# A change to a kernel

A Trainium2 kernel in raw Bass. Each change is traced through the code before it is run; then its result is given, and at the end why.

## The inputs

From the reference program:

~~~python
kernel_name = 'mk_decoder_preln_d1_seqx_r8_756cb6'
~~~

The reference program's inputs, by name, type and shape:

~~~text
x: float32 [4, 256, 256]
ctx_1024: float32 [4, 256, 128]
L0_attn_Wq: float32 [256, 2048]
L0_attn_Wk: float32 [256, 2048]
L0_attn_Wv: float32 [256, 2048]
L0_attn_Wb: float32 [256, 16]
L0_attn_bb: float32 [16]
L0_attn_Wg: float32 [256, 2048]
L0_attn_Wo: float32 [2048, 256]
L0_attn_qconv_w: float32 [2048, 4]
L0_attn_qconv_b: float32 [2048]
L0_attn_kconv_w: float32 [2048, 4]
L0_attn_kconv_b: float32 [2048]
L0_attn_qn_w: float32 [128]
L0_attn_qn_b: float32 [128]
L0_attn_kn_w: float32 [128]
L0_attn_kn_b: float32 [128]
L0_xattn_Wq: float32 [128, 128]
L0_xattn_bq: float32 [128]
L0_xattn_Wk: float32 [128, 128]
L0_xattn_bk: float32 [128]
L0_ffn_gate_weight: float32 [16, 256]
L0_ffn_e_score_correction_bias: float32 [16]
L0_ffn_gate_w: float32 [16, 128, 256]
L0_ffn_up_w: float32 [16, 128, 256]
L0_ffn_down_w: float32 [16, 256, 128]
L0_ffn_sh_gate_w: float32 [256, 256]
L0_ffn_sh_up_w: float32 [256, 256]
L0_ffn_sh_down_w: float32 [256, 256]
~~~

## The kernel

This version passes the check below. Parts that the changes do not touch are left out, as marked.

~~~python
from contextlib import ExitStack
import concourse.bass as bass
from concourse import mybir
F32 = mybir.dt.float32
F32R = mybir.dt.float32r
I32 = mybir.dt.int32
ALU = mybir.AluOpType
ACT = mybir.ActivationFunctionType
AX = mybir.AxisListType
P = 128
B, L, D = 4, 256, 256
T = B * L
TT = T // P
KT = D // P
N = 512
NCH = T // N
BPC = N // L
H = 16
G = 4
NG = H // G
TAPS = 4
PRM = TAPS + 3
DW = L + P
E_ROUTED, E_SHARED = 16, 2
E_ALL = E_ROUTED + E_SHARED
EG = 4
EPG = E_ROUTED // EG
TOPK_GROUP, TOP_K = 2, 4
ROUTED_SCALE = 2.5
EPS = 1e-5
RSQRT_SEED = 1597463007.0
VERY_NEGATIVE = -3.0e38
C_HEAD = B + NCH
C_GROUP = G * C_HEAD + TT + TT // 2
def c_scores(g, k):
    return TT + C_GROUP * g + C_HEAD * k
def c_outputs(g, k):
    return c_scores(g, k) + B
def c_values(g):
    return TT + C_GROUP * g + C_HEAD * G
def c_project(g):
    return c_values(g) + TT
def head(g, k):
    if isinstance(g, int):
        n = G * g + k
        return n // G, n % G
    return g, k
def units(g, k, per, more=0):
    return g * (G * per) + (k * per + more)
def uses(g, k, ring):
    return g * (G // ring) + (k // ring + 1)
class Steps:
    def __init__(self, eng, sem, body=0):
        self.eng, self.sem, self.n, self.g, self.body = eng, sem, 0, 0, body
    def did(self, ins):
        ins.then_inc(self.sem, 1)
        self.n += 1
        return self.n
    def after(self, n):
        if self.n and n:
            self.eng.wait_ge(self.sem, self.g * self.body + n)
    def enter(self, g):
        self.g, self.start = g, self.n
    def leave(self, rounds):
        assert self.n - self.start == self.body, (self.n - self.start, self.body)
        self.g, self.n = 0, self.n + self.body * (rounds - 1)
def decoder_layer(nc, x_in, ctx_in, xw_in, xb_in, wb_in, bb_in, wh_in, prm_in, wv_in, wo_in,
                  rw_in, rb_in, we_in, ident_in, tie_in, out):
    obet_rows = nc.dram_tensor("obet_rows", [H, B * DW], F32).ap()
    route_rows = nc.dram_tensor("route_rows", [E_ROUTED, T], F32).ap()
    ctx = ExitStack()
    with ctx:
        def sb(name, cols, dt=F32, parts=P):
            return ctx.enter_context(nc.sbuf_tensor(name, [parts, cols], dt))
        def sem(name):
            return ctx.enter_context(nc.semaphore(name))
# ... lines 77 to 137 left out
        bank = [ctx.enter_context(nc.psum_tensor(f"bank{i}", [P, N], F32)) for i in range(8)]
        a_ring, t_ring, c_ring = bank[0:2], bank[2:6], bank[6:8]
# ... lines 140 to 148 left out
        t_full, t_drained = sem("t_full"), sem("t_drained")
        c_full, c_drained = sem("c_full"), sem("c_drained")
        w_hi_ready, w_lo_ready = sem("w_hi_ready"), sem("w_lo_ready")
        wv_hi_ready, wv_lo_ready = sem("wv_hi_ready"), sem("wv_lo_ready")
# ... lines 153 to 175 left out
        def _(sp):
# ... lines 177 to 186 left out
            def load_weights(g, k):
                s = k % 2
                if not (isinstance(g, int) and G * g + k < 2):
                    sp.wait_ge(w_hi_ready, units(g, k, 1, -1))
                    sp.wait_ge(w_lo_ready, units(g, k, 1, -1))
                n = G * g + k
                sp.dma_start(w_raw[:, s * 3 * D:(s + 1) * 3 * D],
                             wh_in[bass.ds(n, 1), :, :].rearrange("a p c -> (a p) c")).then_inc(ld_w[s], 16)
            def load_params(g, k):
                s = k % G
                if not (isinstance(g, int) and G * g + k < G):
                    sp.wait_ge(t_drained, units(g, k - G + 1, 16 // 2))
                n = G * g + k
                sp.dma_start(prm[:, s * 2 * PRM:(s + 1) * 2 * PRM],
                             prm_in[bass.ds(n, 1), :, :].rearrange("a p c -> (a p) c")).then_inc(ld_prm[s], 16)
            def load_obet(g, k):
                s = k % 2
                if not (isinstance(g, int) and G * g + k < 2):
                    sp.wait_ge(decay_ready, units(g, k, 1, -1))
                n = G * g + k
                sp.dma_start(obet[:, s * B * DW:(s + 1) * B * DW],
                             obet_rows[bass.ds(n, 1), :].broadcast_to([P, B * DW])).then_inc(ld_obet[s], 16)
            for n in range(2):
                load_weights(0, n)
            for n in range(G):
                load_params(0, n)
            load_weights(0, 2)
            sp.wait_ge(obet_ready, 2)
            sp.dma_start(obet_rows, obetT).then_inc(ld["obet_rows"], 16)
            sp.wait_ge(ld["obet_rows"], 16)
            for n in range(2):
                load_obet(0, n)
            def step(g, k):
                n = G * g + k if isinstance(g, int) else None
                if n is None or n + 3 < H:
                    load_weights(g, k + 3)
                if n is None or n + 4 < H:
                    load_params(g, k + 4)
                if n is None or n + 2 < H:
                    load_obet(g, k + 2)
                if k == 1 and (n is None or g < NG - 1):
                    sp.wait_ge(wv_hi_ready, g + 1)
                    sp.wait_ge(wv_lo_ready, g + 1)
                    sp.dma_start(wv_raw[:, :], wv_in[bass.ds(g + 1, 1), :, :].rearrange("a p c -> (a p) c")
                                 ).then_inc(ld["wv"], 16)
            with sp.Fori(0, NG - 1) as g:
                for k in range(G):
                    step(g, k)
                sp.wait_ge(c_full, c_project(g) + TT // 2)
                sp.dma_start(wo[:, :], wo_in[bass.ds(g + 1, 1), :, :].rearrange("a p c -> (a p) c")
                             ).then_inc(ld["wo"], 16)
            for k in range(G):
                step(NG - 1, k)
            def load_expert(e):
                sp.dma_start(w_raw[:, (e_slot := e[1]) * 3 * D:(e_slot + 1) * 3 * D],
                             we_in[bass.ds(e[0], 1), :, :].rearrange("a p c -> (a p) c")
                             ).then_inc(ld_we[e_slot], 16)
            for s in range(2):
                sp.wait_ge(w_hi_ready, H)
                sp.wait_ge(w_lo_ready, H)
                load_expert((s, s))
            sp.wait_ge(decay_ready, H)
            sp.dma_start(rw, rw_in).then_inc(ld["router"], 16)
            sp.dma_start(rb, rb_in.broadcast_to([P, E_ROUTED])).then_inc(ld["router"], 16)
# ... lines 251 to 257 left out
            def load_route(e, s, before):
                sp.wait_ge(e_weighted, before)
                sp.dma_start(wbc[:, s * T:(s + 1) * T],
                             route_rows[bass.ds(e, 1), :].broadcast_to([P, T])).then_inc(ld_route[s], 16)
# ... lines 262 to 274 left out
        def _(pool):
            def split_low(g, k):
                s = k % 2
                pool.wait_ge(w_hi_ready, units(g, k, 1, 1))
                if not (isinstance(g, int) and G * g + k < 2):
                    pool.wait_ge(a_full, units(g, k - 1, 6))
                w = slice(s * 3 * D, (s + 1) * 3 * D)
                nc.gpsimd.tensor_tensor(w_lo[:, w], w_raw[:, w], w_hi[:, w].bitcast(F32),
                                        ALU.subtract).then_inc(w_lo_ready, 1)
            def split_values(g):
                pool.wait_ge(wv_hi_ready, g + 1)
                nc.gpsimd.tensor_tensor(wv_lo[:, :], wv_raw[:, :], wv_hi[:, :].bitcast(F32),
                                        ALU.subtract).then_inc(wv_lo_ready, 1)
            def last_tap(g, k):
                for u in range(2 * NCH):
                    pool.wait_ge(taps_done, units(g, k, 4, u + 1))
                    y = conv[:, u * N:(u + 1) * N].rearrange("p (b t) -> p b t", b=BPC)[:, :, TAPS - 1:L]
                    r = tap0[:, u * N:(u + 1) * N].rearrange("p (b t) -> p b t", b=BPC)[:, :, 0:L - TAPS + 1]
                    nc.gpsimd.tensor_tensor(y, r, y, ALU.add).then_inc(conv_done, 1)
            split_low(0, 0)
            split_values(0)
            split_low(0, 1)
            last_tap(0, 0)
            split_low(0, 2)
            last_tap(0, 1)
            def step(g, k):
                n = G * g + k if isinstance(g, int) else None
                if n is None or n + 3 < H:
                    split_low(*head(g, k + 3))
                if n is None or n + 2 < H:
                    last_tap(*head(g, k + 2))
                if k == 1 and (n is None or g < NG - 1):
                    pool.wait_ge(c_full, c_values(g - 1) + TT if not isinstance(g, int) or g else TT)
                    split_values(g + 1)
            with pool.Fori(0, NG - 1) as g:
                for k in range(G):
                    step(g, k)
            for k in range(G):
                step(NG - 1, k)
            def expert_low(n, s):
                w = slice(s * 3 * D, (s + 1) * 3 * D)
                pool.wait_ge(w_hi_ready, n + H)
                nc.gpsimd.tensor_tensor(w_lo[:, w], w_raw[:, w], w_hi[:, w].bitcast(F32),
                                        ALU.subtract).then_inc(w_lo_ready, 1)
            def weigh(n, s, first):
                for c in range(NCH):
                    pool.wait_ge(u_prod, (n - 1) * NCH + c + 1)
                    if not first:
                        pool.wait_ge(e_hi, (n - 2) * NCH + c + 1)
                        pool.wait_ge(e_lo, (n - 2) * NCH + c + 1)
                    cc = slice(c * N, (c + 1) * N)
                    nc.gpsimd.tensor_tensor(act_w[:, cc], prod[:, cc], wbc[:, s * T + c * N:s * T + (c + 1) * N],
                                            ALU.mult).then_inc(e_weighted, 1)
            pool.wait_ge(c_drained, c_values(NG - 1) + TT // 2)
            nc.gpsimd.memset(wbc, 1.0).then_inc(ones_ready, 1)
            pool.wait_ge(ones_ready, 1)
            expert_low(1, 0)
            expert_low(2, 1)
            weigh(1, 0, True)
            weigh(2, 1, False)
            with pool.Fori(0, E_ROUTED // 2) as r:
                for s in range(2):
                    pool.wait_ge(e_down, r * 2 + (1 + s))
                    expert_low(r * 2 + (3 + s), s)
                    pool.wait_ge(ld_route[s], r * 16 + 16)
                    weigh(r * 2 + (3 + s), s, False)
        @block.scalar
        def _(act):
            def stream_norm(i, split):
                act.wait_ge(ln_rstd, i + 1)
                for t in range(TT):
                    nc.scalar.activation(x_norm[:, t * D:(t + 1) * D], x[:, t * D:(t + 1) * D],
                                         ACT.Identity, scale=rstd[:, t:t + 1],
                                         bias=nmr[:, t:t + 1]).then_inc(ln_norm, 1)
                for u in range(KT * NCH):
                    act.wait_ge(ln_full, i * KT * NCH + u + 1)
                    nc.scalar.activation(xT[:, u * N:(u + 1) * N], bank[u][:, :],
                                         ACT.Copy).then_inc(ln_copied, 1)
# ... lines 353 to 369 left out
            def high(g, k):
                s = k % 2
                w = slice(s * 3 * D, (s + 1) * 3 * D)
                act.wait_ge(ld_w[s], uses(g, k, 2) * 16)
                if not (isinstance(g, int) and G * g + k < 2):
                    act.wait_ge(a_full, units(g, k - 1, 6))
                nc.scalar.activation(w_hi[:, w], w_raw[:, w], ACT.Copy).then_inc(w_hi_ready, 1)
            def high_values(g):
                act.wait_ge(ld["wv"], g * 16 + 16)
                nc.scalar.activation(wv_hi[:, :], wv_raw[:, :], ACT.Copy).then_inc(wv_hi_ready, 1)
            def raw_qk(g, k):
                act.wait_ge(ld_prm[k % G], uses(g, k, G) * 16)
                for u in range(2 * NCH):
                    act.wait_ge(a_full, units(g, k, 6, u + 1))
                    if not (isinstance(g, int) and G * g + k < 1):
                        act.wait_ge(conv_done, units(g, k - 1, 4, u + 1))
                    o = (k % G) * 2 * PRM + (u // NCH) * PRM
                    nc.scalar.activation(raw[:, u * N:(u + 1) * N], a_ring[u % 2][:, :], ACT.Copy)
                    nc.scalar.activation(tap0[:, u * N:(u + 1) * N], a_ring[u % 2][:, :], ACT.Copy,
                                         scale=prm[:, o:o + 1]).then_inc(a_drained, 1)
            def gates(g, k):
                for c in range(NCH):
                    act.wait_ge(a_full, units(g, k, 6, 4 + c + 1))
                    if not (isinstance(g, int) and G * g + k < G):
                        gg, kk = head(g, k - G)
                        act.wait_ge(c_drained, c_outputs(gg, kk) + NCH)
                    nc.scalar.activation(gate[:, (k % G) * T + c * N:(k % G) * T + (c + 1) * N],
                                         a_ring[c % 2][:, :], ACT.Silu).then_inc(a_drained, 1)
            def silu(g, k, part):
                for u in (2 * part, 2 * part + 1):
                    act.wait_ge(conv_done, units(g, k, 4, u + 1))
                    c = conv[:, u * N:(u + 1) * N]
                    nc.scalar.activation(c, c, ACT.Silu).then_inc(silu_done, 1)
            def normalise(g, k):
                act.wait_ge(rstd_ready, units(g, k, 1, 1))
                for u in range(2 * NCH):
                    act.wait_ge(t_full, units(g, k, 8, u + 1))
                    if not (isinstance(g, int) and G * g + k < 1):
                        act.wait_ge(t_full, units(g, k - 1, 8, 4 + u + 1))
                    for i in range(G):
                        t = u * G + i
                        ins = nc.scalar.activation(tok[:, t * P:(t + 1) * P], t_ring[u][:, i * P:(i + 1) * P],
                                                   ACT.Identity, scale=rstd[:, t:t + 1], bias=nmr[:, t:t + 1])
                    ins.then_inc(t_drained, 1)
            def affine(g, k):
                for u in range(2 * NCH):
                    o = (k % G) * 2 * PRM + (u // NCH) * PRM + TAPS + 1
                    act.wait_ge(t_full, units(g, k, 8, 4 + u + 1))
                    if not (isinstance(g, int) and G * g + k < 1):
                        gg, kk = head(g, k - 1) if isinstance(g, int) else (g, k - 1)
                        act.wait_ge(c_full, c_scores(gg, kk) + B)
                    nc.scalar.activation(qk[:, u * N:(u + 1) * N], t_ring[u][:, :], ACT.Identity,
                                         scale=prm[:, o:o + 1], bias=prm[:, o + 1:o + 2]).then_inc(t_drained, 1)
            high(0, 0)
            high_values(0)
            high(0, 1)
            raw_qk(0, 0)
            gates(0, 0)
            silu(0, 0, 0)
            silu(0, 0, 1)
            high(0, 2)
            raw_qk(0, 1)
            gates(0, 1)
            normalise(0, 0)
            silu(0, 1, 0)
            def step(g, k):
                n = G * g + k if isinstance(g, int) else None
                affine(g, k)
                if n is None or n + 1 < H:
                    silu(*head(g, k + 1), 1)
                if n is None or n + 2 < H:
                    raw_qk(*head(g, k + 2))
                if n is None or n + 3 < H:
                    high(*head(g, k + 3))
                if n is None or n + 1 < H:
                    normalise(*head(g, k + 1))
                if n is None or n + 2 < H:
                    gates(*head(g, k + 2))
                    silu(*head(g, k + 2), 0)
                if k == 1 and (n is None or g < NG - 1):
                    act.wait_ge(c_full, c_values(g - 1) + TT if not isinstance(g, int) or g else TT)
                    high_values(g + 1)
            with act.Fori(0, NG - 1) as g:
                for k in range(G):
                    step(g, k)
            for k in range(G):
                step(NG - 1, k)
            def expert_high(n, s, wait_down):
                w = slice(s * 3 * D, (s + 1) * 3 * D)
                act.wait_ge(ld_we[s], wait_down * 16 + 16 if not isinstance(wait_down, int) else 16 * (wait_down + 1))
                nc.scalar.activation(w_hi[:, w], w_raw[:, w], ACT.Copy).then_inc(w_hi_ready, 1)
            def gate_silu(n, first):
                for c in range(NCH):
                    act.wait_ge(e_full, (n - 1) * 4 + 2 * c + 1)
                    if not first:
                        act.wait_ge(u_prod, (n - 2) * NCH + c + 1)
                    cc = slice(c * N, (c + 1) * N)
                    nc.scalar.activation(silu_g[:, cc], e_ring[2 * c][:, :], ACT.Silu).then_inc(g_silu, 1)
            def act_high(n, first):
                for c in range(NCH):
                    act.wait_ge(e_weighted, (n - 1) * NCH + c + 1)
                    if not first:
                        act.wait_ge(e_down, n - 1)
                    cc = slice(c * N, (c + 1) * N)
                    nc.scalar.activation(act_hi[:, cc], act_w[:, cc], ACT.Copy).then_inc(e_hi, 1)
# ... lines 475 to 486 left out
            for c in range(NCH):
                act.wait_ge(r_tr_full, c + 1)
                nc.scalar.activation(routeT[:, c * N:(c + 1) * N], y_acc[2 + c][0:E_ROUTED, :] if False else bank[c][0:E_ROUTED, :],
                                     ACT.Copy).then_inc(r_tr_ready, 1)
            with act.Fori(0, E_ROUTED // 2) as r:
# ... lines 492 to 497 left out
        def _(dve):
            steps = Steps(dve, dve_step, body=G * 23)
            def norm_factors(tiles, width):
# ... lines 501 to 503 left out
                dif = steps.did(nc.vector.tensor_tensor(s_dif[:, c], me, mo, ALU.subtract))
                nc.vector.tensor_tensor(s_sum[:, c], me, mo, ALU.add)
                nc.vector.tensor_tensor(s_var[:, c], m2e, m2o, ALU.add)
                steps.after(dif)
                a = steps.did(nc.vector.tensor_tensor(s_t[:, c], s_dif[:, c], s_dif[:, c], ALU.mult))
                steps.after(a)
                a = steps.did(nc.vector.scalar_tensor_tensor(
                    out=s_var[:, c], in0=s_t[:, c], scalar=width / 4.0, in1=s_var[:, c],
                    op0=ALU.mult, op1=ALU.add))
                steps.after(a)
                a = steps.did(nc.vector.tensor_scalar(s_var[:, c], s_var[:, c], 1.0 / width, EPS,
                                                      ALU.mult, ALU.add))
                steps.after(a)
                a = steps.did(nc.vector.tensor_scalar(
                    s_y[:, c].bitcast(I32), s_var[:, c].bitcast(I32), -0.5, RSQRT_SEED,
                    ALU.mult, ALU.add))
                for i in range(3):
                    steps.after(a)
# ... lines 522 to 535 left out
            def stream_stats():
                for t in range(TT):
                    ins = nc.vector.bn_stats(stats[:, 6 * t:6 * t + 6], x[:, t * D:(t + 1) * D])
                steps.after(steps.did(ins))
                norm_factors(TT, D).then_inc(ln_rstd, 1)
            def stream_split(i, n):
                for u in range(KT * NCH):
                    uu = slice(u * N, (u + 1) * N)
                    dve.wait_ge(ln_copied, i * KT * NCH + u + 1)
                    a = steps.did(nc.vector.tensor_copy(xT_hi[:, uu], xT[:, uu]))
                    steps.after(a)
                    nc.vector.tensor_tensor(xT_lo[:, uu], xT[:, uu], xT_hi[:, uu].bitcast(F32),
                                            ALU.subtract).then_inc(ln_split, 1)
# ... lines 549 to 577 left out
            nc.vector.tensor_scalar(ob[:, :, 1:L], bt[:, :, 1:L], -1.0, 1.0, ALU.mult,
                                    ALU.add).then_inc(obet_ready, 1)
            nc.vector.tensor_scalar(ob[:, :, L + 1:DW], bt[:, :, P + 1:L], -1.0, 1.0, ALU.mult,
                                    ALU.add).then_inc(obet_ready, 1)
            dve.wait_ge(b_tok_full, 1)
            nc.vector.tensor_copy(beta_tok[:, :], bank[2][:, 0:TT * H]).then_inc(b_tok_ready, 1)
            dve.wait_ge(b_tok_ready, 1)
            bt_v = beta_tok[:, :].rearrange("p (t h) -> p t h", t=TT)
            def scale_values(g, first):
                for t in range(TT):
                    at = t if first else c_values(g) + t
                    dve.wait_ge(c_full, at + 1)
                    gg = 0 if first else g + 1
                    nc.vector.tensor_tensor(
                        values[:, t * N:(t + 1) * N].rearrange("p (h c) -> p h c", h=G),
                        c_ring[t % 2][:, :].rearrange("p (h c) -> p h c", h=G),
                        bt_v[:, t, bass.ds(gg * G, G)].unsqueeze(2).broadcast_to([P, G, P]),
                        ALU.mult).then_inc(c_drained, 1)
            def head_decay(g, k):
                s = k % 2
                dve.wait_ge(ld_obet[s], uses(g, k, 2) * 16)
                if not (isinstance(g, int) and G * g + k < 1):
                    gg, kk = head(g, k - 1) if isinstance(g, int) else (g, k - 1)
                    dve.wait_ge(c_drained, c_scores(gg, kk) + B)
                nc.vector.tensor_tensor_scan(decay[:, :], obet[:, s * B * DW:(s + 1) * B * DW],
                                             dmask[:, :], 0.0, ALU.mult, ALU.add).then_inc(decay_ready, 1)
            def head_stats(g, k, part):
                for u in (2 * part, 2 * part + 1):
                    dve.wait_ge(t_full, units(g, k, 8, u + 1))
                    for i in range(G):
                        t = u * G + i
                        ins = nc.vector.bn_stats(stats[:, 6 * t:6 * t + 6], t_ring[u][:, i * P:(i + 1) * P])
                if part == 0:
                    return
                steps.after(steps.did(ins))
                if not (isinstance(g, int) and G * g + k < 1):
                    dve.wait_ge(t_drained, units(g, k - 1, 8, 4))
            def head_factors():
                norm_factors(2 * TT, P).then_inc(rstd_ready, 1)
            def taps(g, k, part):
                o = (k % G) * 2 * PRM + part * PRM
                if part == 0:
                    dve.wait_ge(ld_prm[k % G], uses(g, k, G) * 16)
                made = []
                for u in (2 * part, 2 * part + 1):
                    dve.wait_ge(a_drained, units(g, k, 6, u + 1))
                    if not (isinstance(g, int) and G * g + k < 1):
                        dve.wait_ge(t_full, units(g, k - 1, 8, u + 1))
                    made.append(steps.did(nc.vector.tensor_scalar(
                        conv[:, u * N:(u + 1) * N], raw[:, u * N:(u + 1) * N],
                        prm[:, o + 3:o + 4], prm[:, o + 4:o + 5], ALU.mult, ALU.add)))
                for back in (1, 2):
                    for i, u in enumerate((2 * part, 2 * part + 1)):
                        y = conv[:, u * N:(u + 1) * N].rearrange("p (b t) -> p b t", b=BPC)[:, :, back:L]
                        r = raw[:, u * N:(u + 1) * N].rearrange("p (b t) -> p b t", b=BPC)[:, :, 0:L - back]
                        steps.after(made[i])
                        ins = nc.vector.scalar_tensor_tensor(
                            out=y, in0=r, scalar=prm[:, o + 3 - back:o + 4 - back], in1=y,
                            op0=ALU.mult, op1=ALU.add)
                        if back == 2:
                            ins.then_inc(taps_done, 1)
                        else:
                            made[i] = steps.did(ins)
            def decayed(g, k, part):
                dve.wait_ge(decay_ready, units(g, k, 1, 1))
                for b in (2 * part, 2 * part + 1):
                    dve.wait_ge(c_full, c_scores(g, k) + (b + 1))
                    bb_ = slice(b * DW, (b + 1) * DW)
                    nc.vector.tensor_tensor(probs[:, bb_], c_ring[b % 2][:, 0:DW], decay[:, bb_],
                                            ALU.mult).then_inc(c_drained, 1)
            def gated_out(g, k):
                if not (isinstance(g, int) and g < 1):
                    dve.wait_ge(c_full, c_project(g - 1) + TT // 2)
                dve.wait_ge(a_drained, units(g, k, 6, 6))
                for c in range(NCH):
                    dve.wait_ge(c_full, c_outputs(g, k) + (c + 1))
                    nc.vector.tensor_tensor(gated[:, k * T + c * N:k * T + (c + 1) * N], c_ring[c % 2][:, :],
                                            gate[:, k * T + c * N:k * T + (c + 1) * N],
                                            ALU.mult).then_inc(c_drained, 1)
            def add_projection(g):
                for u in range(TT // 2):
                    dve.wait_ge(c_full, c_project(g) + (u + 1))
                    xs = x[:, u * N:(u + 1) * N]
                    nc.vector.tensor_tensor(xs, c_ring[u % 2][:, :], xs, ALU.add).then_inc(c_drained, 1)
            taps(0, 0, 0)
            taps(0, 0, 1)
            scale_values(0, True)
            head_decay(0, 0)
            head_stats(0, 0, 0)
            head_stats(0, 0, 1)
            head_factors()
            taps(0, 1, 0)
            taps(0, 1, 1)
            def step(g, k):
                n = G * g + k if isinstance(g, int) else None
                if n is None or n + 1 < H:
                    head_stats(*head(g, k + 1), 0)
                    head_stats(*head(g, k + 1), 1)
                    head_factors()
                decayed(g, k, 0)
                decayed(g, k, 1)
                if n is None or n + 2 < H:
                    taps(*head(g, k + 2), 0)
                    taps(*head(g, k + 2), 1)
                gated_out(g, k)
                if n is None or n + 1 < H:
                    head_decay(*head(g, k + 1))
                if k == G - 1:
                    if n is None or g < NG - 1:
                        scale_values(g, False)
                        add_projection(g)
                    else:
                        for u in range(TT // 2):
                            dve.wait_ge(c_full, c_values(g) + (u + 1))
                            xs = x[:, u * N:(u + 1) * N]
                            nc.vector.tensor_tensor(xs, c_ring[u % 2][:, :], xs, ALU.add).then_inc(c_drained, 1)
            dve.wait_ge(c_drained, TT)
            with dve.Fori(0, NG - 1) as g:
                steps.enter(g)
                for k in range(G):
                    step(g, k)
            steps.leave(NG - 1)
            for k in range(G):
                step(NG - 1, k)
            dve.wait_ge(c_drained, c_values(NG - 1) + TT // 2)
            stream_stats()
            for u in range(TT // 2):
                dve.wait_ge(x_mix_full, u + 1)
                xs = x[:, u * N:(u + 1) * N]
                nc.vector.tensor_tensor(xs, bank[4 + u][:, :], xs, ALU.add).then_inc(x_mixed, 1)
            dve.wait_ge(x_mixed, TT // 2)
            stream_stats()
            stream_split(2, 1)
            def u_times(n, first):
                for c in range(NCH):
                    dve.wait_ge(e_full, (n - 1) * 4 + 2 * c + 2)
                    dve.wait_ge(g_silu, (n - 1) * NCH + c + 1)
                    if not first:
                        dve.wait_ge(e_weighted, (n - 2) * NCH + c + 1)
                    cc = slice(c * N, (c + 1) * N)
                    nc.vector.tensor_tensor(prod[:, cc], e_ring[2 * c + 1][:, :], silu_g[:, cc],
                                            ALU.mult).then_inc(u_prod, 1)
            def act_low(n, first):
                for c in range(NCH):
                    dve.wait_ge(e_hi, (n - 1) * NCH + c + 1)
                    cc = slice(c * N, (c + 1) * N)
                    nc.vector.tensor_tensor(act_lo[:, cc], act_w[:, cc], act_hi[:, cc].bitcast(F32),
                                            ALU.subtract).then_inc(e_lo, 1)
# ... lines 726 to 731 left out
            def op(ins):
                steps.after(steps.did(ins))
            op(nc.vector.tensor_tensor(sc3, score.rearrange("p (t e) -> p t e", t=TT),
                                       rb.unsqueeze(1).broadcast_to([P, TT, E_ROUTED]), ALU.add))
            c4 = choice.rearrange("p (q e) -> p e q", e=EPG)
            hi1, lo1, hi2, lo2, top, sec = (gpair[:, i * 32:(i + 1) * 32] for i in range(6))
# ... lines 738 to 744 left out
            op(nc.vector.tensor_tensor(sec, sec, lo1, ALU.max))
            op(nc.vector.tensor_tensor(top, top, sec, ALU.add))
            def ranks(dst, src, n, tri):
                v = src.rearrange("p (t e) -> p t e", t=TT)
                other = v.unsqueeze(2).broadcast_to([P, TT, n, n])
                own = v.unsqueeze(3).broadcast_to([P, TT, n, n])
                a = cmp_a[:, 0:TT * n * n].rearrange("p (t e f) -> p t e f", t=TT, e=n)
                b = cmp_b[:, 0:TT * n * n].rearrange("p (t e f) -> p t e f", t=TT, e=n)
                mask = tri.rearrange("p (e f) -> p e f", e=n).unsqueeze(1).broadcast_to([P, TT, n, n])
                op(nc.vector.tensor_tensor(b, other, own, ALU.is_equal))
                op(nc.vector.tensor_tensor(b, b, mask, ALU.mult))
                op(nc.vector.tensor_tensor(a, other, own, ALU.is_gt))
                op(nc.vector.tensor_tensor(a, a, b, ALU.add))
                op(nc.vector.tensor_reduce(dst.rearrange("p (t e) -> p t e", t=TT), a, op=ALU.add, axis=AX.X))
            ranks(gmask, top, EG, tie[:, E_ROUTED * E_ROUTED:])
            op(nc.vector.tensor_scalar(gmask, gmask, TOPK_GROUP - 0.5, None, ALU.is_lt))
            gm4 = gmask.unsqueeze(2).broadcast_to([P, TT * EG, EPG])
            m4 = masked.rearrange("p (q e) -> p q e", e=EPG)
            op(nc.vector.tensor_tensor(m4, choice.rearrange("p (q e) -> p q e", e=EPG), gm4, ALU.mult))
            op(nc.vector.tensor_scalar(gmask, gmask, -VERY_NEGATIVE, VERY_NEGATIVE, ALU.mult, ALU.add))
            op(nc.vector.tensor_tensor(m4, m4, gm4, ALU.add))
            ranks(rank, masked, E_ROUTED, tie[:, 0:E_ROUTED * E_ROUTED])
# ... lines 767 to 782 left out
            for u in range(TT // 2):
                dve.wait_ge(y_full, u + 1)
                xs = x[:, u * N:(u + 1) * N]
                nc.vector.tensor_tensor(xs, y_acc[u][:, :], xs, ALU.add).then_inc(y_added, 1)
        @block.tensor
        def _(pe):
            def mm(o, l, r, start, stop):
                return nc.tensor.matmul(o, l, r, start=start, stop=stop)
            def mm3(o, l_hi, l_lo, r_hi, r_lo, start, stop, loose=False):
                nc.tensor.matmul(o, l_hi, r_lo, start=start, stop=False, skip_group_check=loose)
                nc.tensor.matmul(o, l_lo, r_hi, start=False, stop=False, skip_group_check=loose)
                return nc.tensor.matmul(o, l_hi, r_hi, start=False, stop=stop, skip_group_check=loose)
            def stream_transpose(i):
                for u in range(KT * NCH):
                    kt, c = divmod(u, NCH)
                    for j in range(G):
                        t = c * G + j
                        pe.wait_ge(ln_norm, i * TT + t + 1)
                        ins = nc.tensor.transpose(bank[u][:, j * P:(j + 1) * P],
                                                  x_norm[:, t * D + kt * P:t * D + (kt + 1) * P], ident[:, :])
                    ins.then_inc(ln_full, 1)
# ... lines 804 to 837 left out
            def xs_(t_, kt, a, b):
                return t_[:, kt * T + a:kt * T + b]
            def values_of(g, first):
                pe.wait_ge(wv_lo_ready, 1 if first else g + 2)
                for t in range(TT):
                    at = t if first else c_values(g) + t
                    if not first or t >= 2:
                        pe.wait_ge(c_drained, at - 1)
                    for kt in range(KT):
                        w = slice(kt * N, (kt + 1) * N)
                        ins = mm3(c_ring[t % 2][:, :], xs_(xT_hi, kt, t * P, (t + 1) * P),
                                  xs_(xT_lo, kt, t * P, (t + 1) * P), wv_hi[:, w], wv_lo[:, w],
                                  kt == 0, kt == KT - 1)
                    ins.then_inc(c_full, 1)
            def project_in(g, k, what):
                s = k % 2
                if what == 0:
                    pe.wait_ge(w_lo_ready, units(g, k, 1, 1))
                for c in range(NCH):
                    u = what * NCH + c
                    if not (isinstance(g, int) and G * g + k < 1 and u < 2):
                        pe.wait_ge(a_drained, units(g, k, 6, u - 1))
                    for kt in range(KT):
                        o = s * 3 * D + what * D + kt * P
                        ins = mm3(a_ring[c % 2][:, :], w_hi[:, o:o + P], w_lo[:, o:o + P],
                                  xs_(xT_hi, kt, c * N, (c + 1) * N), xs_(xT_lo, kt, c * N, (c + 1) * N),
                                  kt == 0, kt == KT - 1)
                    ins.then_inc(a_full, 1)
            def to_tokens(g, k):
                for u in range(2 * NCH):
                    pe.wait_ge(silu_done, units(g, k, 4, u + 1))
                    if not (isinstance(g, int) and G * g + k < 1):
                        pe.wait_ge(t_drained, units(g, k, 8, u - 3))
                    for i in range(G):
                        t = u * G + i
                        ins = nc.tensor.transpose(t_ring[u][:, i * P:(i + 1) * P], conv[:, t * P:(t + 1) * P],
                                                  ident[:, :])
                    ins.then_inc(t_full, 1)
            def to_features(g, k):
                for u in range(2 * NCH):
                    pe.wait_ge(t_drained, units(g, k, 8, u + 1))
                    for i in range(G):
                        t = u * G + i
                        ins = nc.tensor.transpose(t_ring[u][:, i * P:(i + 1) * P], tok[:, t * P:(t + 1) * P],
                                                  ident[:, :])
                    ins.then_inc(t_full, 1)
            def scores(g, k, part):
                if part == 0:
                    pe.wait_ge(t_drained, units(g, k, 8, 8))
                for b in (2 * part, 2 * part + 1):
                    pe.wait_ge(c_drained, c_scores(g, k) + (b - 1))
                    q0, k0 = b * L, T + b * L
                    mm(c_ring[b % 2][:, 0:L], qk[:, k0:k0 + P], qk[:, q0:q0 + L], True, True)
                    mm(c_ring[b % 2][:, L:DW], qk[:, k0 + P:k0 + L], qk[:, q0 + P:q0 + L],
                       True, True).then_inc(c_full, 1)
            def outputs(g, k):
                for c in range(NCH):
                    for i in range(BPC):
                        b = c * BPC + i
                        pe.wait_ge(c_drained, c_scores(g, k) + max(b + 1, B - 1 + c))
                        v0 = values[:, (2 * b) * N + k * P:(2 * b) * N + (k + 1) * P]
                        v1 = values[:, (2 * b + 1) * N + k * P:(2 * b + 1) * N + (k + 1) * P]
                        o = c_ring[c % 2]
                        mm(o[:, i * L:(i + 1) * L], v0, probs[:, b * DW:b * DW + L], True, False)
                        ins = mm(o[:, i * L + P:(i + 1) * L], v1, probs[:, b * DW + L:(b + 1) * DW], False, True)
                    ins.then_inc(c_full, 1)
            def project_out(g, at):
                pe.wait_ge(ld["wo"], g * 16 + 16)
                pe.wait_ge(c_drained, c_outputs(g, G - 1) + NCH)
                for u in range(TT // 2):
                    pe.wait_ge(c_drained, at + (u - 1))
                    for i in range(2):
                        t = 2 * u + i
                        for h in range(G):
                            ins = mm(c_ring[u % 2][:, i * D:(i + 1) * D],
                                     gated[:, h * T + t * P:h * T + (t + 1) * P],
                                     wo[:, h * D:(h + 1) * D], h == 0, h == G - 1)
                    ins.then_inc(c_full, 1)
            pe.wait_ge(ln_split, KT * NCH)
            for what in range(3):
# ... lines 918 to 920 left out
            to_tokens(0, 0)
            for what in range(3):
                project_in(0, 1, what)
            def step(g, k):
                n = G * g + k if isinstance(g, int) else None
                to_features(g, k)
                if n is None or n + 2 < H:
                    project_in(*head(g, k + 2), 0)
                if n is None or n + 1 < H:
                    to_tokens(*head(g, k + 1))
                if n is None or n + 2 < H:
                    project_in(*head(g, k + 2), 1)
                scores(g, k, 0)
                if n is None or n + 2 < H:
                    project_in(*head(g, k + 2), 2)
                scores(g, k, 1)
                outputs(g, k)
                if k == G - 1:
                    if n is None or g < NG - 1:
                        values_of(g, False)
                        project_out(g, c_project(g))
                    else:
                        project_out(g, c_values(g))
            with pe.Fori(0, NG - 1) as g:
                for k in range(G):
                    step(g, k)
            for k in range(G):
                step(NG - 1, k)
            stream_transpose(1)
            pe.wait_ge(x_attT_ready, KT * NCH)
            pe.wait_ge(ln_copied, 2 * KT * NCH)
            for u in range(TT // 2):
                for i in range(2):
                    t = 2 * u + i
                    for nt in range(KT):
                        ins = mm(bank[4 + u][:, i * D:(i + 1) * D], xT[:, nt * T + t * P:nt * T + (t + 1) * P],
                                 attT[:, nt * T + (t // KT) * L:nt * T + (t // KT + 1) * L],
                                 nt == 0, nt == KT - 1)
                ins.then_inc(x_mix_full, 1)
# ... lines 960 to 968 left out
            def gate_up(n, s, first):
                pe.wait_ge(w_lo_ready, n + H)
                for c in range(NCH):
                    for j in range(2):
                        if not first:
                            pe.wait_ge(g_silu if j == 0 else u_prod, (n - 2) * NCH + c + 1)
                        for kt in range(KT):
                            o = s * 3 * D + j * D + kt * P
                            ins = mm3(e_ring[2 * c + j][:, :], w_hi[:, o:o + P], w_lo[:, o:o + P],
                                      xs_(xT_hi, kt, c * N, (c + 1) * N), xs_(xT_lo, kt, c * N, (c + 1) * N),
                                      kt == 0, kt == KT - 1)
                        ins.then_inc(e_full, 1)
            def down(n, s, first, last):
                o = s * 3 * D + 2 * D
                for t in range(TT):
                    if t % G == 0:
                        pe.wait_ge(e_lo, (n - 1) * NCH + t // G + 1)
                    tt = slice(t * P, (t + 1) * P)
                    ins = mm3(y_acc[t // 2][:, (t % 2) * D:(t % 2 + 1) * D], act_hi[:, tt], act_lo[:, tt],
                              w_hi[:, o:o + D], w_lo[:, o:o + D], first and t % 2 == 0, last, loose=True)
                    if last and t % 2:
                        ins.then_inc(y_full, 1)
                if not last:
                    ins.then_inc(e_down, 1)
            pe.wait_ge(ln_split, 2 * KT * NCH)
# ... lines 994 to 1016 left out
def kernel(**inputs):
# ... lines 1018 to 1021 left out
    def tiles(w):
        return w.reshape(KT, P, -1).transpose(1, 0, 2)
    def tokens(v):
        return v.reshape(TT, P, D).transpose(1, 0, 2).reshape(P, TT * D)
# ... lines 1026 to 1036 left out
    def up(w):
        return w.reshape(-1, P, KT, P).transpose(0, 3, 2, 1).reshape(-1, P, D)
# ... lines 1039 to 1061 left out
    args = [nc.dram_tensor(k, v.shape, mybir.dt.from_np(v.dtype), kind="ExternalInput").ap()
            for k, v in arrays.items()]
    out = nc.dram_tensor("out_x", [P, TT * D], F32, kind="ExternalOutput").ap()
# ... lines 1065 to 1069 left out
~~~

## The check

Each version is built for the chip and then run in the instruction-level simulator with its race detector on. The run must end, and the outputs must be finite and agree with the reference within bounds. A version can fail by a data race, a semaphore race, a deadlock, NaN or inf, wrong values, a read of memory that it has not written, or a refusal by the build. The simulator fills memory that was never written with NaN and refuses most reads of bytes that still belong to an earlier tile.

## Change 1, to the kernel above

~~~diff
--- before.py
+++ after.py
@@ -208,7 +208,7 @@
                              obet_rows[bass.ds(n, 1), :].broadcast_to([P, B * DW])).then_inc(ld_obet[s], 16)
             for n in range(2):
                 load_weights(0, n)
-            for n in range(G):
+            for n in range(3):
                 load_params(0, n)
             load_weights(0, 2)
             sp.wait_ge(obet_ready, 2)
@@ -220,8 +220,8 @@
                 n = G * g + k if isinstance(g, int) else None
                 if n is None or n + 3 < H:
                     load_weights(g, k + 3)
-                if n is None or n + 4 < H:
-                    load_params(g, k + 4)
+                if n is None or n + 3 < H:
+                    load_params(g, k + 3)
                 if n is None or n + 2 < H:
                     load_obet(g, k + 2)
                 if k == 1 and (n is None or g < NG - 1):
@@ -229,13 +229,15 @@
                     sp.wait_ge(wv_lo_ready, g + 1)
                     sp.dma_start(wv_raw[:, :], wv_in[bass.ds(g + 1, 1), :, :].rearrange("a p c -> (a p) c")
                                  ).then_inc(ld["wv"], 16)
+            step(0, 0)
             with sp.Fori(0, NG - 1) as g:
-                for k in range(G):
+                for k in range(1, G):
                     step(g, k)
+                step(g + 1, 0)
                 sp.wait_ge(c_full, c_project(g) + TT // 2)
                 sp.dma_start(wo[:, :], wo_in[bass.ds(g + 1, 1), :, :].rearrange("a p c -> (a p) c")
                              ).then_inc(ld["wo"], 16)
-            for k in range(G):
+            for k in range(1, G):
                 step(NG - 1, k)
             def load_expert(e):
                 sp.dma_start(w_raw[:, (e_slot := e[1]) * 3 * D:(e_slot + 1) * 3 * D],
@@ -304,12 +306,14 @@
                 if n is None or n + 2 < H:
                     last_tap(*head(g, k + 2))
                 if k == 1 and (n is None or g < NG - 1):
-                    pool.wait_ge(c_full, c_values(g - 1) + TT if not isinstance(g, int) or g else TT)
+                    pool.wait_ge(c_full, c_scores(g, 0))
                     split_values(g + 1)
+            step(0, 0)
             with pool.Fori(0, NG - 1) as g:
-                for k in range(G):
+                for k in range(1, G):
                     step(g, k)
-            for k in range(G):
+                step(g + 1, 0)
+            for k in range(1, G):
                 step(NG - 1, k)
             def expert_low(n, s):
                 w = slice(s * 3 * D, (s + 1) * 3 * D)
@@ -447,12 +451,14 @@
                     gates(*head(g, k + 2))
                     silu(*head(g, k + 2), 0)
                 if k == 1 and (n is None or g < NG - 1):
-                    act.wait_ge(c_full, c_values(g - 1) + TT if not isinstance(g, int) or g else TT)
+                    act.wait_ge(c_full, c_scores(g, 0))
                     high_values(g + 1)
+            step(0, 0)
             with act.Fori(0, NG - 1) as g:
-                for k in range(G):
+                for k in range(1, G):
                     step(g, k)
-            for k in range(G):
+                step(g + 1, 0)
+            for k in range(1, G):
                 step(NG - 1, k)
             def expert_high(n, s, wait_down):
                 w = slice(s * 3 * D, (s + 1) * 3 * D)
@@ -646,17 +652,16 @@
                     nc.vector.tensor_tensor(probs[:, bb_], c_ring[b % 2][:, 0:DW], decay[:, bb_],
                                             ALU.mult).then_inc(c_drained, 1)
             def gated_out(g, k):
-                if not (isinstance(g, int) and g < 1):
-                    dve.wait_ge(c_full, c_project(g - 1) + TT // 2)
+                dve.wait_ge(c_full, c_scores(g, 0))
                 dve.wait_ge(a_drained, units(g, k, 6, 6))
                 for c in range(NCH):
                     dve.wait_ge(c_full, c_outputs(g, k) + (c + 1))
                     nc.vector.tensor_tensor(gated[:, k * T + c * N:k * T + (c + 1) * N], c_ring[c % 2][:, :],
                                             gate[:, k * T + c * N:k * T + (c + 1) * N],
                                             ALU.mult).then_inc(c_drained, 1)
-            def add_projection(g):
-                for u in range(TT // 2):
-                    dve.wait_ge(c_full, c_project(g) + (u + 1))
+            def add_projection(at, some):
+                for u in some:
+                    dve.wait_ge(c_full, at + (u + 1))
                     xs = x[:, u * N:(u + 1) * N]
                     nc.vector.tensor_tensor(xs, c_ring[u % 2][:, :], xs, ALU.add).then_inc(c_drained, 1)
             taps(0, 0, 0)
@@ -674,30 +679,38 @@
                     head_stats(*head(g, k + 1), 0)
                     head_stats(*head(g, k + 1), 1)
                     head_factors()
-                decayed(g, k, 0)
-                decayed(g, k, 1)
-                if n is None or n + 2 < H:
+                if k == 0 and n != 0:
+                    at = c_project(g - 1)
+                    add_projection(at, (0,))
                     taps(*head(g, k + 2), 0)
+                    add_projection(at, (1,))
                     taps(*head(g, k + 2), 1)
+                    add_projection(at, (2, 3))
+                    decayed(g, k, 0)
+                    decayed(g, k, 1)
+                else:
+                    decayed(g, k, 0)
+                    decayed(g, k, 1)
+                    if n is None or n + 2 < H:
+                        taps(*head(g, k + 2), 0)
+                        taps(*head(g, k + 2), 1)
                 gated_out(g, k)
                 if n is None or n + 1 < H:
                     head_decay(*head(g, k + 1))
                 if k == G - 1:
                     if n is None or g < NG - 1:
                         scale_values(g, False)
-                        add_projection(g)
                     else:
-                        for u in range(TT // 2):
-                            dve.wait_ge(c_full, c_values(g) + (u + 1))
-                            xs = x[:, u * N:(u + 1) * N]
-                            nc.vector.tensor_tensor(xs, c_ring[u % 2][:, :], xs, ALU.add).then_inc(c_drained, 1)
+                        add_projection(c_values(g), range(TT // 2))
             dve.wait_ge(c_drained, TT)
+            step(0, 0)
             with dve.Fori(0, NG - 1) as g:
                 steps.enter(g)
-                for k in range(G):
+                for k in range(1, G):
                     step(g, k)
+                step(g + 1, 0)
             steps.leave(NG - 1)
-            for k in range(G):
+            for k in range(1, G):
                 step(NG - 1, k)
             dve.wait_ge(c_drained, c_values(NG - 1) + TT // 2)
             stream_stats()
@@ -930,6 +943,8 @@
                     to_tokens(*head(g, k + 1))
                 if n is None or n + 2 < H:
                     project_in(*head(g, k + 2), 1)
+                if k == 0 and n != 0:
+                    project_out(g - 1, c_project(g - 1))
                 scores(g, k, 0)
                 if n is None or n + 2 < H:
                     project_in(*head(g, k + 2), 2)
@@ -938,13 +953,14 @@
                 if k == G - 1:
                     if n is None or g < NG - 1:
                         values_of(g, False)
-                        project_out(g, c_project(g))
                     else:
                         project_out(g, c_values(g))
+            step(0, 0)
             with pe.Fori(0, NG - 1) as g:
-                for k in range(G):
+                for k in range(1, G):
                     step(g, k)
-            for k in range(G):
+                step(g + 1, 0)
+            for k in range(1, G):
                 step(NG - 1, k)
             stream_transpose(1)
             pe.wait_ge(x_attT_ready, KT * NCH)
~~~

### Trace

1. The diff, hunk by hunk.
 - SP prologue: three `load_params` instead of four (`prm`, `ld_prm`).
 - SP `step`: parameters are loaded at distance 3 (slot `(k+3)%4`, wait on `t_drained`).
 - SP loop: rotated to `step(0, 0)`, then `k` = 1..3 and `step(g + 1, 0)`, with the `wo` load after that; the tail is `k` = 1..3.
 - Pool and ACT: the `c_full` wait before `split_values` and `high_values` becomes `c_scores(g, 0)`; both loops are rotated.
 - DVE `gated_out`: waits `c_full >= c_scores(g, 0)`.
 - DVE `add_projection(at, some)`: generalised, and moved into the next group's `k == 0` step, between `taps` and before `decayed`. The loop is rotated (`c_ring`, `x`, `c_drained`).
 - PE: `project_out(g - 1, ...)` moves into the next group's `k == 0` step, after `project_in(..., 1)` and before `scores`. The loop is rotated.

2. Constants: T=1024, TT=8, G=4, NG=4, B=4, NCH=2. `C_HEAD`=6 and `C_GROUP`=24+8+4=36. So `c_scores(g,k)`=8+36g+6k, `c_values(g)`=32+36g, `c_project(g)`=40+36g.

3. Parameter loads. `step(0, 0)` loads head 3 into slot 3 with no wait, since 3 < G. `step(0,1)` in the loop has non-int `g` and loads k=4, waiting `t_drained >= units(g, 0, 8)` = 8 when g=0. That is head 0's four normalise and four affine drains; the affine ones are the last readers of slot 0. At `step(g+1,0)` the wait is `units(g+1,-1,8)` = 32(g+1)-8+8 = 32 for g=0, which covers heads 0..3. Slot 3 is free by then. The last load comes from n=12, head 15. All heads are covered.

4. SP ordering in the rotated step. For g=0, `step(1,0)` calls `load_weights(1,3)`, waiting `w_hi_ready >= 6`, and `load_obet(1,2)`, waiting `decay_ready >= 5`. `high(1,1)` gives 6 in ACT's `step(0,2)`. `head_decay` of head 4 gives 5 in DVE's `step(0,3)`. SP then waits `c_full >= 44` and loads the second `wo`, so `wo` is not overwritten before projection 0 ends.

5. `c_full` counts on PE. The first values give 8. Group 0 heads reach 32, and `values_of(0, False)` reaches 40. `project_out(0, 40)` now sits in step (1,0) and gives 41..44, then `scores(1,0)` starts at 44 = `c_scores(1,0)`. Counts and banks agree. `c_drained` on DVE follows the same order: `scale_values` to 40, `add_projection` to 44, `decayed` to 48. The numbering holds.

6. The DVE `Steps` body: `step(0,0)` before the loop adds its steps. In the loop, three steps plus one make the same four, so the 4*23 body and `g * body + n` still agree. The new `gated_out` wait at g=1 is 44, the end of projection 0, which protects `gated`. For g=0 it is 8, already met. `high_values(g+1)` waits 8+36g, past `values_of(g-1)`, which ends at 36g+4. These are covered.

7. Question: does any ACT wait before the projection rely on the projection having come first? ACT's `step(g', 0)` with g' = `g + 1` starts with `affine(g', 0)`. Its guard is `if not (isinstance(g, int) and G * g + k < 1)`, then `gg, kk = head(g, k - 1) if isinstance(g, int) else (g, k - 1)`. In the loop g' is a register expression, so the pair is (g', -1). The wait is `act.wait_ge(c_full, c_scores(gg, kk) + B)` = 8 + 36g' - 6 + 4 = 36g' + 6. At g'=1 that is 42. The true count for head 3's scores is `c_scores(0,3)+4` = 30, so the formula skips the 12 values and projections between groups. It asks for two of the four projection increments.

8. In the earlier version PE reached 44 before its step (1,0), so 42 was met. Now PE enters step (1,0) with `c_full` = 40. Reaching 42 needs `project_out` u=0 and u=1, which stand after `to_features(1,0)`, `project_in(1,2,0)`, `to_tokens(1,1)` and `project_in(1,2,1)` in program order.

9. Can PE reach `project_out` without `affine(1,0)`?
 - `to_features(1,0)`, u: `t_drained >= 32+u+1`, supplied by `normalise(1,0)` in ACT's `step(0,3)`. This passes.
 - `project_in(1,2,0)`: `w_lo_ready >= 7`, supplied by Pool's `step(0,3)` and by `high` in ACT's `step(0,3)`. `a_drained >= 35` and 36 come from `gates(1,1)` in the same ACT step. This passes.
 - `to_tokens(1,1)`, u=0: `silu_done >= 21` is met by `silu(1,1,0)` in ACT's `step(0,3)`. Then `pe.wait_ge(t_drained, units(g, k, 8, u - 3))` = 40 - 3 = 37.
 `t_drained` stands at 32 after heads 0..3 and at 36 after `normalise(1,0)`. The 37th increment is `affine(1,0)` u=0, whose wait is `c_full >= 42`. PE stops at 37 and ACT stops at 42.

10. Could another engine break the cycle? `c_full` is incremented only by PE in the printed code. ACT increments `t_drained` in `normalise` and `affine`, and `normalise(1,1)` comes after `affine(1,0)` in ACT's in-order stream. DVE stands at `head_stats(1,1)`, waiting `t_full >= 41` from the blocked `to_tokens(1,1)`. SP and Pool only wait further on. Even past `to_tokens` u=0, `silu_done >= 23` and `a_drained >= 37` also come from ACT code after that affine. Nothing releases it.

11. Does the register form perhaps not apply? `step(g + 1, 0)` inside `act.Fori` builds from the loop register, and the code's own `isinstance(g, int)` split treats loop values as non-int. The first loop trip, g=0, already hits the stop.

12. Weighing: the numbering, the `wo` and `gated` reuse and the parameter slots close. The PE and ACT cycle in step (1,0) is independent of timing: ACT needs `c_full` 42, and PE needs `t_drained` 37 before it can give 41. The left-out lines (parts of `kernel` and `norm_factors` included) do not bear on it. No certain fault was found in group 0 before it. The forecast is a deadlock in the first trip of the rotated loop.

Verdict before the run: it deadlocks (chance of passing: 3 in 100).

### Result

The version deadlocked.

~~~text
DeadlockException: Deadlock detected!
simulate(): machine quiescent with 18 timeline(s) still parked — deadlock:
  Core 0: PE waits for ACT, ACT waits for PE.
  The program has branches, so an instruction said to be still to come may never run.
  Core 0: PE is stuck at I-4194 (Matmult, kernel.py:886): t_drained (Sem125) is 36 and must be >= 37. ACT I-756 (Acti
~~~

## Trying a fix

Steps 7 and 9 found it: PE's `t_drained` 36 against 37 is `to_tokens(1, 1)`; the cut ACT line is likely `affine(1, 0)`. Repair: count from `(g - 1, G - 1)`, giving 30. `gates` overcounts alike, harmlessly; corrected, its first-trip count would be negative.

~~~diff
--- before.py
+++ after.py
@@ -421,5 +421,5 @@
                     act.wait_ge(t_full, units(g, k, 8, 4 + u + 1))
                     if not (isinstance(g, int) and G * g + k < 1):
-                        gg, kk = head(g, k - 1) if isinstance(g, int) else (g, k - 1)
+                        gg, kk = (g - 1, G - 1) if k == 0 else (g, k - 1)
                         act.wait_ge(c_full, c_scores(gg, kk) + B)
                     nc.scalar.activation(qk[:, u * N:(u + 1) * N], t_ring[u][:, :], ACT.Identity,
~~~

`affine(1, 0)` now waits for 30, the last score of head 3, so `qk` stays protected and `t_drained` can reach 40 before the projection. In register form `k == 0` occurs only with `g + 1`, so no count is negative. `gates(1, 2)` asks `c_drained` 38, which `scale_values` meets with 40. The remaining risk is a race hidden behind the deadlock; the printed waits on `gated`, `wo` and the banks appear to close. Chance of passing: 88 in 100.

The patched version passed the check.

The pass bears out the diagnosis for the simulator; the patched version was not run on a chip. The patch cures the fault: `affine` waits for the last scores that read the previous head's `qk`, and no order is added. It gives up no part of the change. The surplus count in `gates` at `k` = 2 and 3 of the register form stays. The try's "its first-trip count would be negative" holds for `k` = 3 alone, where the corrected count is -4 and would need a guard. At `k` = 2 the register form occurs only with `g + 1`, so the corrected first-trip count is 26 and no guard is needed.

## Why change 1 failed

The rule comes from the code: `c_scores` is linear in `k` within one group only, so `k = -1` with a register group does not name the previous group's last head. It does not step back over the 12 increments of `values_of` and `project_out`, so its count is 12 too high. Before the change, PE issued that projection ahead of the next group's first step, which hid the surplus. A chip would hang too (not run): the waits are program semaphores, and the Trainium skill's TensorE page gives ScalarE a strict FIFO and matmuls program order.

The trace in hindsight. The forecast of a deadlock was right, and by the real cause. Steps 7 to 9 decided it. Step 3 has two false expressions. "waiting `t_drained >= units(g, 0, 8)`" should be `units(g, 1, 8)`, which is 8 at g=0. "`units(g+1,-1,8)` = 32(g+1)-8+8" should be `units(g+1, 0, 8)`, which is 32 at g=0. Both final values stand, and so does its conclusion.

The result settles step 11's doubt about the register form. The PE call that gives the first 8 counts of `c_full` is in left-out lines, but the offset `TT` in `c_scores` and DVE's waits in `scale_values(0, True)` fix that number. The pass of the patched version agrees with what steps 4 to 6 found about the numbering and the reuse of `wo` and `gated`.

To carry over. When a loop is rotated or a counted block is moved past a group boundary, recompute every wait threshold whose index steps back past the start of a group, such as `k - 1` at `k = 0` or `k - G` at `k < G`. Then check that the increments it asks for can still be reached without the waiter.
